# A change to a kernel

A Trainium2 kernel in raw Bass. Each change is traced through the code before it is run; then its result is given, and at the end why.

## The inputs

From the reference program:

~~~python
kernel_name = 'mk_macaron_d1_jaxref_r8_a52be8'
_drawn_inputs = setup_inputs
def setup_inputs(seed: int=0):
    np.random.seed(seed)
    _w = jnp.asarray
    def _L0_attn_setup():
        import jax, jax.numpy as jnp
        import numpy as np
        E = 256
        H = 3
        key = jax.random.key(seed)
        ks = jax.random.split(key, 6)
        B, N = (4, 256)
        x = jax.random.normal(ks[0], (B, N, E), dtype=jnp.float32)
        Wq = jax.random.normal(ks[1], (H, E, E), dtype=jnp.float32) * 0.02
        Wk = jax.random.normal(ks[2], (H, E, E), dtype=jnp.float32) * 0.02
        Wv = jax.random.normal(ks[3], (H, E, E), dtype=jnp.float32) * 0.02
        fc_w = jax.random.normal(ks[4], (E, E), dtype=jnp.float32) * 0.02
        fc_b = jax.random.normal(ks[5], (E,), dtype=jnp.float32) * 0.02
        return {'x': x, 'Wq': Wq, 'Wk': Wk, 'Wv': Wv, 'fc_w': fc_w, 'fc_b': fc_b}
    _L0_attn_in = _L0_attn_setup()
    def _L0_ffn_setup():
        import jax, jax.numpy as jnp
        import numpy as np
        B, S, H = (1, 128, 256)
        F = 128
        E = 16
        K = 2
        NS = 1
        ROUTE_SCALE = 1.0
        key = jax.random.key(seed)
        ks = jax.random.split(key, 8)
        def w(k, shape, fan_in):
            return jax.random.normal(k, shape, jnp.float32) * fan_in ** (-0.5)
        return {'hidden_states': jax.random.normal(ks[0], (B, S, H), jnp.float32), 'gate_w': w(ks[1], (H, E), H), 'expert_bias': jnp.zeros((E,), jnp.float32), 'shared_gate_w': w(ks[2], (H, F * NS), H), 'shared_up_w': w(ks[3], (H, F * NS), H), 'shared_down_w': w(ks[4], (F * NS, H), F * NS), 'experts_gate_up': w(ks[5], (E, H, 2 * F), H), 'experts_down': w(ks[6], (E, F, H), F)}
    _L0_ffn_in = _L0_ffn_setup()
    _d = {'L0_attn_x': _L0_attn_in['x'], 'L0_attn_Wq': _L0_attn_in['Wq'], 'L0_attn_Wk': _L0_attn_in['Wk'], 'L0_attn_Wv': _L0_attn_in['Wv'], 'L0_attn_fc_w': _L0_attn_in['fc_w'], 'L0_attn_fc_b': _L0_attn_in['fc_b'], 'L0_ffn_gate_w': _L0_ffn_in['gate_w'], 'L0_ffn_expert_bias': _L0_ffn_in['expert_bias'], 'L0_ffn_shared_gate_w': _L0_ffn_in['shared_gate_w'], 'L0_ffn_shared_up_w': _L0_ffn_in['shared_up_w'], 'L0_ffn_shared_down_w': _L0_ffn_in['shared_down_w'], 'L0_ffn_experts_gate_up': _L0_ffn_in['experts_gate_up'], 'L0_ffn_experts_down': _L0_ffn_in['experts_down']}
    _x0 = _d['L0_attn_x']
    _d['L0_attn_x'] = jax.random.normal(jax.random.fold_in(jax.random.key(seed), 1), (4, 512, 256), dtype=_x0.dtype)
    del _x0
    return _d
def setup_inputs(seed=0):
    import zlib
    import numpy as np
    out = dict(_drawn_inputs(seed))
    spreads = {'L0_ffn_expert_bias': (0.0, 0.1)}
    factors = {'L0_attn_Wq': 8.0,
     'L0_attn_Wk': 8.0,
     'L0_attn_Wv': 6.719,
     'L0_attn_fc_w': 7.094,
     'L0_attn_fc_b': 4.942}
    for name, (base, spread) in spreads.items():
        noise = np.random.default_rng([zlib.crc32(name.encode()), seed]).standard_normal(out[name].shape)
        drawn = base * np.exp(spread * noise) if base else spread * noise
        out[name] = jnp.asarray(drawn.astype(out[name].dtype))
    for name, factor in factors.items():
        out[name] = (out[name] * factor).astype(out[name].dtype)
    return out
~~~

## The kernel

This version passes the check below. Parts that the changes do not touch are left out, as marked.

~~~python
from contextlib import ExitStack
import numpy as np
import concourse.bass as bass
from concourse import mybir
F32 = mybir.dt.float32
F32R = mybir.dt.float32r
F16 = mybir.dt.float16
I32 = mybir.dt.int32
U32 = mybir.dt.uint32
ALU = mybir.AluOpType
ACT = mybir.ActivationFunctionType
AX = mybir.AxisListType.X
# ... lines 13 to 19 left out
def macaron(nc, x_in, w_pack, wq, wk, wv, fc_t, fc_b, gate, bias, pack, out):
    B, N, H = x_in.shape
    T = B * N
    NT = T // P
    TB = N // P
    KH = H // P
# ... lines 26 to 29 left out
    TOPK = 2
# ... lines 31 to 43 left out
    WCOLS = KH * 2 * F + H
# ... lines 45 to 58 left out
    NI = SLOT_TILES
    LATE_T = (B - 1) * TB
    FULL_TILES = (LATE_T * TOPK * P - E * (P - 1)) // P + 1
    EARLY_TILES = LATE_T * TOPK + E - 1
    TILES = (NI, NI)
    BASE = (0, NI)
    DONE = (NI, NI + NI)
# ... lines 66 to 80 left out
    BATCH_PAIRS = N // PAIR
# ... lines 82 to 98 left out
        on = sum(i in DVE_SPLITS for i in range(n + 1))
# ... lines 100 to 109 left out
    xT_dram = nc.dram_tensor("xT_dram", (B - 1, P, KH, N), F32, kind="Internal").ap()
    pe, act, dve, pool, sp = nc.tensor, nc.scalar, nc.vector, nc.gpsimd, nc.sync
    with ExitStack() as ctx:
# ... lines 113 to 121 left out
        with nc.sbuf_tensor("late_pair", [P, NT, TOPK, H], F32) as late_pair:
            pass
        with nc.sbuf_tensor("xn_all", [P, NT, H], F32) as xn_all, nc.sbuf_tensor("x_front", [P, 2, KH, N], F32R) as x_front:
            pass
        with (nc.sbuf_tensor("pick_lane", [P, len(pairs_of), P], F16) as pick_lane,
              nc.sbuf_tensor("pick_tile", [P, NT, TOPK, SLOT_TILES + 1], F16) as pick_tile):
# ... lines 128 to 130 left out
        xT = sbuf("xT", [P, 2, 2, KH, N], F32R)
        g_sp = sbuf("g_sp", [P, 2, KH, N], F32R)
        with nc.sbuf_tensor("stage_more", [P, 2048], F32) as stage_more:
            pass
        with nc.sbuf_tensor("xt_late", [P, 3, 2, KH, P], F32R) as xt_late:
            pass
        e_sp = sbuf("e_sp", [P, 2, 2, N], F32R)
# ... lines 138 to 140 left out
        route = sbuf("route", [P, 7, NT * E], F32)
# ... lines 142 to 144 left out
        before = sbuf("before", [P, P], F16)
# ... lines 146 to 182 left out
        softmax_row = sbuf("softmax_row", [P, 3, 2, 1], F32)
        row_max, row_sum, row_inv = (softmax_row[:, i] for i in range(3))
        bank = [ctx.enter_context(nc.psum_tensor(f"bank{i}", [P, BANK], F32)) for i in range(8)]
        fcb_sb = route[:, 6, 0:H]
        stages = [buf[:, i * WCOLS:(i + 1) * WCOLS] for buf in (stage, raw, stage_more) for i in range(2)]
        fold_in = [route[:, 0:4, :].rearrange("p (m k) h -> p m k h", m=2),
                   stage_more[:, 0:1024].rearrange("p (m k h) -> p m k h", m=2, k=KH)]
        late_flat = xn_all[:].rearrange("p t h -> p (t h)")
        late_rows = late_flat[:, 0:TB * ROW].rearrange("p (t w) -> p t w", t=TB)
        xn_late = [raw[:, at:at + H] for at in (2 * WCOLS, 2 * WCOLS + H)]
        pair_buf = stage[:].rearrange("p (i h) -> p i h", i=PAIRS)
        xt32 = [route[:, 4 + i, :].rearrange("p (k n) -> p k n", k=KH) for i in range(2)]
        front_x = [[x_front[:], xT[:, 1], xT[:, 0], g_sp[:]], [xT[:, 0], x_front[:], g_sp[:], xT[:, 1]]]
        shared_h = [xn[:].rearrange("p i h -> p (i h)"), raw[:, 2 * WCOLS:2 * WCOLS + N]]
# ... lines 197 to 202 stand in the diff
        y_buf = [pair_buf, raw[:, 0:Y_BUFS * H].rearrange("p (i h) -> p i h", i=Y_BUFS)]
        zero_rows = stage[:, ROWS * ROW:ROWS * ROW + ROW]
        slab_src = stage[:, 0:TB * ROW].rearrange("p (i h) -> p i h", i=TB)
        late_logits = bank[6][:, P:P + TB * E]
        addr, addr_i = tile_sb, lane[:].bitcast(I32)
        here = lane_no16[:].bitcast(F32).rearrange("p (t e) -> p t e", t=TB)
        h_buf = raw[:, 1792:2048].rearrange("p (i f) -> p i f", i=2)
        ht_rows = e_sp[:].rearrange("p a s n -> p (a s n)")[:, 12 * P:16 * P].rearrange("p (i s n) -> p i s n", s=2, n=P)
        xt_rings = [xT[:, 1].rearrange("p s k n -> p (s k n)")[:, 0:6 * KH * P].rearrange(
            "p (i s k n) -> p i s k n", s=2, k=KH, n=P), xt_late[:]]
        e32 = raw[:, 0:2 * N].rearrange("p (i n) -> p i n", i=2)
        XT_BANKS, GU_BANKS, HT_BANK, Y_BANKS, FRONT_BANK, SIDE_BANK = (0, 1), (2, 3), 4, (5, 7), 6, 7
        S_BANKS, G_BANKS, V_BANK, O_BANKS = (0, 1), (2, 6), 3, (4, 5)
        FIRST_T_BANKS, FIRST_G_BANKS, LATE_T_BANKS = (7, 0), (1, 7), (6, 4)
# ... lines 217 to 222 left out
        def tiles_by_expert(i, n=1):
            v = route[:, i:i + n, :].rearrange("p n (t e) -> p n t e", t=NT)
# ... lines 225 to 240 left out
        fixed_at = top8_at[:].rearrange("p t k -> p (t k)").bitcast(F32)
        tile_id = slot_i[:].rearrange("p k t -> p (k t)")
        list_le = fixed_at[:, 0:LISTED]
        list_part = fixed_at[:, LISTED:3 * LISTED].rearrange("p (i n) -> p i n", i=2)
        list_first, slab_full = tile_at[:, 0:LISTED + 1], shift[:]
        gather_f = gather_at[:].bitcast(F32)
        full_neg, in_full = gather_f[:, 0:E + 1], gather_f[:, E + 1:2 * E + 1]
        def logits_t(r, b):
            return bank[4 + b % 2 if r == 0 else 6][0:E, :]
        def late_score(r, b):
            return score_t[1 if r == 1 else b % 2]
        def rank_batch(b):
            return bank[SIDE_BANK if b < B - 1 else FRONT_BANK][:, 0:(TB + 1) * E].rearrange("p (t e) -> p t e", t=TB + 1)
        def o_tile(q):
# ... lines 255 to 268 stand in the diff
            return ((0, 1), (4, 5), (4, 5), (2, 3))[b]
        def g_bank(b, h, f):
            return FIRST_G_BANKS[f] if b == h == 0 else G_BANKS[f]
        s_zeroed, s_const, s_small, s_fcb = sem("s_zeroed"), sem("s_const"), sem("s_small"), sem("s_fcb")
        s_x = sems("s_x", B)
        s_stage = sems("s_stage", STAGES)
        s_whi, s_wlo_pool, s_wlo_dve = sem("s_whi"), sem("s_wlo_pool"), sem("s_wlo_dve")
        s_raw, s_fold, s_fold_hi, s_fold_lo = sems("s_raw", 2), sem("s_fold"), sem("s_fold_hi"), sem("s_fold_lo")
        s_stat, s_aggr, s_var, s_rstd = sems("s_stat", 3), sems("s_aggr", 3), sems("s_var", 3), sems("s_rstd", 3)
        s_xn_prev, s_xn_attn = sem("s_xn_prev"), sem("s_xn_attn")
        s_xn_out, s_xT, s_back = sem("s_xn_out"), sems("s_xT", 2), sems("s_back", B - 1)
        s_back_hi, s_back_lo = sem("s_back_hi"), sem("s_back_lo")
        s_prev_t, s_prev_copy, s_prev_router = sem("s_prev_t"), sem("s_prev_copy"), sem("s_prev_router")
        s_gate_hi, s_gate_lo, s_warm = sem("s_gate_hi"), sem("s_gate_lo"), sem("s_warm")
        s_front_var, s_front_pow, s_front_neg, s_front_rstd = (sem("s_front_var"), sem("s_front_pow"),
# ... lines 284 to 288 left out
        s_shi, s_slo, s_sy, s_ssink = sem("s_shi"), sem("s_slo"), sem("s_sy"), sem("s_ssink")
# ... lines 290 to 303 left out
        s_gu, s_silu, s_act = sem("s_gu"), sem("s_silu"), sem("s_act")
# ... lines 305 to 334 left out
        def pe_program():
# ... lines 336 to 420 left out
            def shared_gu(r, b):
                c = r * B + b
                x = front_x[r][b]
                if r == 0:
                    pe.wait_ge(s_pair_lo, (b + 1) * BATCH_PAIRS)
                elif b < B - 1:
                    pe.wait_ge(s_back_lo, b + 1)
                else:
                    pe.wait_ge(s_pair_lo, FRONT_PAIRS + BATCH_PAIRS)
                if c == 0:
                    pe.wait_ge(s_wlo_dve, 1)
                if r == 0 and b >= EARLY_SHARED:
                    pe.wait_ge(s_hT_lo, DONE[r])
                    pe.wait_ge(s_y_copy, DONE[r])
                    pe.wait_ge(s_act, DONE[r])
                elif r == 1 and b == 0:
                    pe.wait_ge(s_mix_add, LATE_T)
# ... lines 438 to 444 stand in the diff
                    if c == B and half == 1:
                        pe.wait_ge(s_mix_add, NT)
                    lhs = [[(w_hi, w_lo)[part][:, E * WCOLS + k * GU + half * F:E * WCOLS + k * GU + (half + 1) * F]
                            for part in range(2)] for k in range(KH)]
                    rhs = [[x[:, part, k, :] for part in range(2)] for k in range(KH)]
                    three_pass(bank[shared_banks(r, b)[half]][:], lhs, rhs).then_inc(done, 1)
            def shared_y(r, b, halves=(0, 1)):
                c = r * B + b
                pe.wait_ge(s_slo, c + 1)
                if r == 0 and b == 0:
                    pe.wait_ge(s_pair_lo, FRONT_PAIRS)
                if r == 0 and b >= EARLY_SHARED:
                    pe.wait_ge(s_xt_lo, DONE[r])
                at = E * WCOLS + KH * GU
                for q in range(2 * halves[0], 2 * halves[-1] + 2):
                    if q % 2 == 0 and r == 0 and b == 2:
                        pe.wait_ge(s_ssink, 2 * c - 1 + q // 2)
                    m = three_pass(bank[shared_y_banks(r, b)[q // 2]][:, q % 2 * H:(q % 2 + 1) * H],
                                   [[shared_turned(r, b)[:, part, q * P:(q + 1) * P] for part in range(2)]],
                                   [[w_hi[:, at:at + H], w_lo[:, at:at + H]]])
                    if q % 2 == 1:
                        m.then_inc(s_sy, 1)
# ... lines 467 to 542 left out
            def first_g(f, n):
# ... lines 544 to 550 left out
                rhs = [[xT[:, 0, part, k, at] for part in range(2)] for k in range(KH)]
# ... lines 552 to 566 left out
            def ffn(r, between, lo=0, hi=NI):
                base = BASE[r]
                xt_ring = xt_rings[r]
                weights, expert = {}, {}
                def pick_weights(j):
                    late = r == 1 and j >= FULL_TILES
                    i = j - lo
# ... lines 574 to 582 left out
                again = r == 1 and lo > 0
                for s in range(lo, hi + LAG):
                    d, g, v = s - LAG, s - 1, s - H_LAG
                    if lo <= v < hi:
                        pe.wait_ge(s_act, base + v + 1)
                        if base + v > 0:
                            pe.wait_ge(s_hT_lo, base + v)
                        if v == 0 and r == 0:
                            pe.wait_ge(s_ssink, 2 * EARLY_SHARED)
                        elif v == 0:
                            pe.wait_ge(s_mix_add, NT)
                        if r == 1 and v == 0:
                            pe.wait_ge(s_pair_lo, FRONT_PAIRS + BATCH_PAIRS)
                        pe.transpose(bank[HT_BANK][:, 0:P], h_buf[:, v % 2, :], ident[:]).then_inc(s_hT, 1)
                    if s < hi:
                        pe.wait_ge((s_row_late if r == 1 else s_row)[s % ROWS], row_value(s))
                        if s < 2:
                            if r == 0:
                                pe.wait_ge(s_ssink, 2)
                            else:
                                pe.wait_ge(s_exp, U - 1 + s)
                        elif again and s < lo + 2:
                            pe.wait_ge(s_ssink, 2 * B + 3 + s - lo)
                        turn(bank[XT_BANKS[s % 2]], row_buf[r][:, s % ROWS, 0:H]).then_inc(s_xt, 1)
# ... lines 607 to 623 stand in the diff
                            pe.wait_ge(s_wlo_dve, splits_by(g + 1, True))
                        pe.wait_ge(s_xt_lo, base + g + 1)
                        lhs = [[xt_ring[:, g % 3, part, k, :] for part in range(2)] for k in range(KH)]
                        rhs = [[weights[g](part, k * GU, GU) for part in range(2)] for k in range(KH)]
                        three_pass(bank[GU_BANKS[g % 2]][:, 0:GU], lhs, rhs).then_inc(s_gu, 1)
                        if g + 1 < hi:
                            weights[g + 1] = pick_weights(g + 1)
                    if d >= lo:
                        w = weights.pop(d)
                        if v >= hi:
                            pe.wait_ge(s_hT_lo, base + d + 1)
                        if d > 1:
                            pe.wait_ge(s_y_copy, base + d - 1)
                        elif d == 1 and r == 0:
                            pe.wait_ge(s_score, 1)
                        elif d == 0 and r == 1:
                            pe.wait_ge(s_ssink, 2 * B + 2)
# ... lines 641 to 644 left out
            def make_g(b, h, f):
# ... lines 646 to 653 left out
                elif n == KH:
                    pe.wait_ge(s_ssink, 2 * B)
                pe.wait_ge(s_g_lo, n - 1)
                lhs = [[a_sp[:, part, h, k, f * P:(f + 1) * P] for part in range(2)] for k in range(KH)]
                rhs = [[xT[:, b % 2, part, k, :] for part in range(2)] for k in range(KH)]
                three_pass(bank[G_BANKS[f]][:], lhs, rhs).then_inc(s_g, 1)
            def attn_scores(u, b, h, i):
# ... lines 661 to 665 left out
                for k in range(KH):
                    pe.wait_ge(s_g_lo, 2 * (b * HEADS + h) + k + 1)
                    lhs = [[xT[:, b % 2, part, k, keys] for part in range(2)]]
# ... lines 669 to 671 left out
            def attn_values(u, b, h, m):
# ... lines 673 to 675 left out
                else:
                    pe.wait_ge(s_ssink, 2 * B)
                pe.wait_ge(s_fold_lo, HEADS + h + 1)
                lhs = [[xT[:, b % 2, part, k, keys] for part in range(2)] for k in range(KH)]
                rhs = [[b_sp[:, part, h, k, :] for part in range(2)] for k in range(KH)]
                three_pass(bank[V_BANK][:, 0:H], lhs, rhs).then_inc(s_v, 1)
            def mix(w):
# ... lines 683 to 687 left out
                if w == 0:
                    pe.wait_ge(s_ssink, 2 * (B - 1))
                elif first:
# ... lines 691 to 708 left out
                        yield
                    pack_table(False)
                    yield
            def late_front(s):
                if s == 1:
                    late_turn(0)
                    late_turn(1)
                elif s == 2:
                    front_router(1, B - 1)
                elif s == 3:
                    turn_scores(1, B - 1)
                    shared_y(1, 0)
                    rank_again(B - 1)
                elif s == 6:
# ... lines 723 to 730 stand in the diff
            for b in range(1, B):
                front_turn(2 * b)
                front_router(0, b - 1)
                front_turn(2 * b + 1)
                if b > 1:
                    turn_scores(0, b - 2)
            turn_scores(0, B - 2)
            front_router(0, B - 1)
            turn_scores(0, B - 1)
            rank_tokens(0, False)
            rank_tokens(0, True)
            shared_gu(0, 0)
            shared_gu(0, 1)
            pack_experts(0)
            index_tokens(0)
            shared_y(0, 0)
            folded = iter(range(len(folds)))
            def between1(s):
                if s == 1:
                    shared_y(0, 1)
                if s in FOLD_STEPS:
                    fold(next(folded))
            ffn(0, between1)
            shared_gu(0, 2)
            shared_gu(0, 3)
            fold(next(folded))
            shared_y(0, 2)
            shared_y(0, 3)
# ... lines 759 to 771 left out
                    for f in range(KH):
                        make_g(nxt[0], nxt[1], f)
                if u == 0:
                    attn_values(u, b, h, m)
                attn_scores(u, b, h, m)
                if late is not None:
                    mix(late)
                side_pieces(u, b, attn_side, ffn_side)
                if u > 0:
                    attn_values(u, b, h, m)
                if u == LAST_FOLD_UNIT:
                    fold(next(folded))
                side_pieces_late(u, b, ffn_side)
            run(ffn_side[B - 1])
            for w in MIXED_LATER:
# ... lines 787 to 799 stand in the diff
            act.dma_start(bias_sb[:], bias).then_inc(s_small, 16)
            def split_weight(n):
                cols = slice(order[n] * WCOLS, (order[n] + 1) * WCOLS)
                act.wait_ge(s_stage[PLACE[n]], 16 * stage_turn(n))
                act.copy(w_hi[:, cols], stages[PLACE[n]]).then_inc(s_whi, 1)
            def prev_front(b):
                for q in range(TB + 2):
                    if 1 <= q <= TB:
                        t = b * TB + q - 1
                        act.wait_ge(s_prev_t, t + 1)
                        if t >= 2:
                            act.wait_ge(s_prev_router, t - 1)
                            act.wait_ge(s_xT[t % 2], 16 * (t // 2))
                        act.copy(xt32[t % 2], bank[SIDE_BANK][:, 0:KH * P].rearrange(
                            "p (k n) -> p k n", k=KH)).then_inc(s_prev_copy, 1)
# ... lines 815 to 836 left out
            def front_sigmoid(r, b):
# ... lines 838 to 841 left out
                elif r == 1:
# ... lines 843 to 850 left out
            def shared_silu(r, b):
                c = r * B + b
                act.wait_ge(s_sg, c + 1)
                if c >= 2:
                    act.wait_ge(s_slo, c - 1)
                if r == 0 and b >= EARLY_SHARED:
                    act.wait_ge(s_hT, DONE[r])
                if r == 0 and b == 1:
                    act.wait_ge(s_score_t, B)
                elif r == 1 and b % 2 == 1:
                    act.wait_ge(s_score_t, B + 1)
                elif r == 1:
                    act.wait_ge(s_g, 2 * B * HEADS)
                act.activation(shared_gated(r, b), bank[shared_banks(r, b)[0]][:], ACT.Silu).then_inc(s_ssilu, 1)
            def shared_hi(r, b):
# ... lines 866 to 869 left out
                elif c > 0:
# ... lines 871 to 880 left out
            def first_hi(n):
# ... lines 882 to 885 left out
                act.copy(xT[:, 0, 0, :, n * PAIR:(n + 1) * PAIR],
                         bank[FIRST_T_BANKS[n]][:].rearrange("p (k n) -> p k n", k=KH)).then_inc(s_first_hi, 1)
            def attn_front(b):
                for _ in range(TB + 1):
                    yield
                for q in range(TB + 1):
                    if q > 0:
# ... lines 893 to 897 left out
                        elif b == 1 and q == 1:
                            act.wait_ge(s_gu, NI)
                        act.copy(xT[:, b % 2, 0, :, (q - 1) * P:q * P],
# ... lines 901 to 903 left out
            def ffn(r, between, lo=0, hi=NI, mid=lambda s: None):
                base = BASE[r]
                xt_ring = xt_rings[r]
                for s in range(lo, hi + LAG):
                    d, g, v = s - LAG, s - 1, s - H_LAG
                    if lo <= v < hi:
                        act.wait_ge(s_hT, base + v + 1)
                        if v >= 2:
                            act.wait_ge(s_y, base + v - 1)
                        elif r == 1:
                            act.wait_ge(s_o, U)
                        act.copy(ht_rows[:, v % 2, 0], bank[HT_BANK][:, 0:P]).then_inc(s_hT_hi, 1)
                    if s < hi:
                        act.wait_ge(s_xt, base + s + 1)
                        if s >= 3:
                            act.wait_ge(s_gu, base + s - 2)
                        elif r == 1:
                            act.wait_ge(s_o, U if s == 2 else U - 1)
                        act.copy(xt_ring[:, s % 3, 0], bank[XT_BANKS[s % 2]][:, 0:KH * P].rearrange(
                            "p (k n) -> p k n", k=KH)).then_inc(s_xt_hi, 1)
                    mid(s)
                    if lo <= g < hi:
                        act.wait_ge(s_gu, base + g + 1)
                        if g >= 2:
                            act.wait_ge(s_hT, base + g - 1)
                        elif r == 0:
                            act.wait_ge(s_slo, EARLY_SHARED)
                        else:
                            act.wait_ge(s_prev_t, LATE_T)
                        act.activation(h_buf[:, g % 2, :], bank[GU_BANKS[g % 2]][:, 0:F], ACT.Silu).then_inc(s_silu, 1)
                    if d >= lo:
                        act.wait_ge(s_y, base + d + 1)
                        if r == 0 and d in (0, 3):
                            act.wait_ge(s_wlo_dve, splits_by(14 + d // 3, True))
                        if d >= Y_BUFS:
                            if r == 0:
                                act.wait_ge(s_y_out[d % Y_BUFS], y_out_value[d - Y_BUFS])
                            else:
                                act.wait_ge(s_pair[d % Y_BUFS], y_put_value[d - Y_BUFS])
                        elif r == 1:
                            act.wait_ge(s_e_lo, U)
                        act.copy(y_buf[r][:, d % Y_BUFS, :], bank[Y_BANKS[d % 2]][:, 0:H]).then_inc(s_y_copy, 1)
                    between(s)
# ... lines 947 to 954 left out
                    yield
                yield from prev_front(b - 1)
            def table_of(function, n):
                act.wait_ge(s_warm, n)
                act.activation(row_sum[:, 0], minus_half[:, 0:1], function).then_inc(s_warm, 1)
            def late_front(s):
                if s == 0:
                    shared_silu(1, 0)
                elif s == 1:
                    front_hi(1, FRONT_PAIRS - 2)
                    front_hi(1, FRONT_PAIRS - 1)
                elif s == 4:
                    back_hi(1)
                elif s == 5:
# ... lines 969 to 976 stand in the diff
                    table_of(ACT.Sigmoid, 3)
                    front_sigmoid(1, B - 1)
                    table_of(ACT.Silu, 4)
                    keep_score(1)
            act.wait_ge(s_zeroed, 1)
            act.activation(score[:, 0, 0:1], minus_half[:, 0:1], ACT.Sigmoid).then_inc(s_warm, 1)
            act.wait_ge(s_small, 32)
            act.copy(gate_sp[:, 0], gate_raw[:]).then_inc(s_gate_hi, 1)
            split_weight(0)
            split_weight(1)
            front_norm(0)
            front_norm(1)
            front_hi(0, 0)
            front_hi(0, 1)
# ... lines 991 to 1010 left out
            shared_silu(0, 0)
            for n in LOADED[8:11]:
                split_weight(n)
            shared_silu(0, 1)
# ... lines 1015 to 1023 left out
            ffn(0, between1)
            shared_silu(0, 2)
            shared_silu(0, 3)
# ... lines 1027 to 1064 left out
                               accum_out=row_sum[:, i, :]).then_inc(s_exp, 1)
                if u > 0:
                    split_e(u)
                act.wait_ge(s_v, u + 1)
                act.wait_ge(s_inv_sum, u + 1)
                if u == 0:
                    act.wait_ge(s_sy, 2 * B)
                act.mul(v_sp[:, i, 0, :], bank[V_BANK][:, 0:H], row_inv[:, i, :]).then_inc(s_v_hi, 1)
                if u == 0:
                    split_e(u)
                if u == LAST_FOLD_UNIT:
                    fold_split(next(folded))
                side_pieces_late(u, b, ffn_side)
            run(ffn_side[B - 1])
            act.wait_ge(s_inv_sum, U)
# ... lines 1080 to 1088 stand in the diff
                act.dma_start(out_rows[q], x_sb[:, q, :]).then_inc(s_out, 16)
        def dve_program():
            routed = 0
            def chained(instruction):
                nonlocal routed
                routed += 1
                instruction.then_inc(s_route, 1)
                dve.wait_ge(s_route, routed)
            def split_weight(n):
                cols = slice(order[n] * WCOLS, (order[n] + 1) * WCOLS)
                dve.wait_ge(s_whi, LOADED.index(n) + 1)
                dve.tensor_tensor(w_lo[:, cols], stages[PLACE[n]], w_hi[:, cols].bitcast(F32),
                                  ALU.subtract).then_inc(s_wlo_dve, 1)
            def norm_stats(k, t):
                dve.bn_stats(stats[:, t // TB % 3, t % TB, :], x_sb[:, t, :]).then_inc(s_stat[k], 1)
# ... lines 1104 to 1146 left out
            def shared_mul(r, b):
                c = r * B + b
                up = bank[shared_banks(r, b)[1]][:]
                dve.wait_ge(s_ssilu, c + 1)
                dve.wait_ge(s_su, c + 1)
                dve.tensor_tensor(up, up, shared_gated(r, b), ALU.mult).then_inc(s_smul, 1)
            def shared_lo(r, b):
                dve.wait_ge(s_shi, r * B + b + 1)
                dve.tensor_tensor(shared_turned(r, b)[:, 1], bank[shared_banks(r, b)[1]][:], shared_turned(r, b)[:, 0].bitcast(F32),
                                  ALU.subtract).then_inc(s_slo, 1)
            def shared_sink(r, b, halves=(0, 1)):
                c = r * B + b
                for half in halves:
                    rows = x_sb[:, b * TB + 2 * half:b * TB + 2 * half + 2, :]
                    dve.wait_ge(s_sy, 2 * c + half + 1)
                    if r == 0:
                        dve.wait_ge(s_row_norm, (b + 1) * TB)
                    else:
                        dve.wait_ge(s_mix_add, (b + 1) * TB)
                        dve.wait_ge(s_row_norm, NT + TB)
                    dve.scalar_tensor_tensor(out=rows, in0=bank[shared_y_banks(r, b)[half]][:].rearrange("p (i h) -> p i h", i=2), scalar=0.5,
                                             in1=rows, op0=ALU.mult, op1=ALU.add).then_inc(s_ssink, 1)
            def choose(r, t0, t1):
# ... lines 1170 to 1176 left out
                elif t1 == NT:
# ... lines 1178 to 1241 left out
            def tile_table(late):
# ... lines 1243 to 1263 left out
                chained(dve.tensor_scalar(ends[:], ends[:], float(FULL_TILES * P), None, ALU.min))
                yield
                chained(dve.tensor_scalar(tile_of[:, 2:3], tile_start, float((FULL_TILES - 1) * P), None, ALU.min))
# ... lines 1267 to 1275 left out
            def list_rest():
# ... lines 1277 to 1288 left out
                chained(dve.tensor_scalar(rounded[:, 0:1], rounded[:, 0:1], float(FULL_TILES * P), None, ALU.add))
# ... lines 1290 to 1299 left out
                dve.tensor_scalar(tile_of[:, 2:3], tile_start, float(FULL_TILES * P), None, ALU.add).then_inc(s_route, 1)
# ... lines 1301 to 1363 left out
            def routing_weights(r, t0, t1):
# ... lines 1365 to 1367 left out
                elif t1 == NT:
# ... lines 1369 to 1391 left out
            def combine(t):
                for k in range(TOPK):
# ... lines 1394 to 1399 left out
                    else:
                        dve.wait_ge(s_ssink, t // 2 + 1)
# ... lines 1402 to 1404 left out
            def combine_two(t0):
                for k in range(TOPK):
                    for t in (t0, t0 + 1):
                        if k == 0:
                            dve.wait_ge(*pairs_loaded[t])
                            dve.wait_ge(s_ssink, 2 * B + t // 2 + 1)
# ... lines 1411 to 1427 left out
            def first_lo(n):
                at = slice(n * PAIR, (n + 1) * PAIR)
                dve.wait_ge(s_first_hi, n + 1)
                dve.tensor_tensor(xT[:, 0, 1, :, at],
                                  bank[FIRST_T_BANKS[n]][:].rearrange("p (k n) -> p k n", k=KH),
                                  xT[:, 0, 0, :, at].bitcast(F32), ALU.subtract).then_inc(s_first_lo, 1)
            def first_front():
                first_combine(0)
                shared_lo(0, 2)
# ... lines 1437 to 1439 left out
                shared_lo(0, 3)
# ... lines 1441 to 1445 left out
                shared_sink(0, 2, (0,))
                first_rows(1)
                shared_sink(0, 2, (1,))
                shared_sink(0, 3, (0,))
                first_lo(1)
                shared_sink(0, 3, (1,))
            def attn_front(b):
# ... lines 1453 to 1462 left out
                for q in range(TB + 1):
                    t = b * TB + q
                    if q > 0:
                        dve.wait_ge(s_attn_hi, t - TB)
                        dve.tensor_tensor(xT[:, b % 2, 1, :, (q - 1) * P:q * P],
                                          bank[SIDE_BANK][:, 0:KH * P].rearrange("p (k n) -> p k n", k=KH),
                                          xT[:, b % 2, 0, :, (q - 1) * P:q * P].bitcast(F32),
# ... lines 1470 to 1481 left out
            def ffn(r, between, lo=0, hi=NI, mid=lambda s: None):
                base = BASE[r]
                xt_ring = xt_rings[r]
                for s in range(lo, hi + LAG):
                    g, v = s - 1, s - H_LAG
                    if r == 1 and s < hi:
                        keep_id(s)
                    if lo <= v < hi:
                        dve.wait_ge(s_hT_hi, base + v + 1)
                        dve.tensor_tensor(ht_rows[:, v % 2, 1], bank[HT_BANK][:, 0:P],
                                          ht_rows[:, v % 2, 0].bitcast(F32), ALU.subtract).then_inc(s_hT_lo, 1)
                    if s < hi:
                        dve.wait_ge(s_xt_hi, base + s + 1)
                        dve.tensor_tensor(xt_ring[:, s % 3, 1],
                                          bank[XT_BANKS[s % 2]][:, 0:KH * P].rearrange("p (k n) -> p k n", k=KH),
                                          xt_ring[:, s % 3, 0].bitcast(F32), ALU.subtract).then_inc(s_xt_lo, 1)
                    mid(s)
                    if lo <= g < hi:
                        dve.wait_ge(s_silu, base + g + 1)
                        dve.tensor_tensor(h_buf[:, g % 2, :], h_buf[:, g % 2, :], bank[GU_BANKS[g % 2]][:, F:GU],
                                          ALU.mult).then_inc(s_act, 1)
                    between(s)
# ... lines 1504 to 1554 left out
            def late_front():
# ... lines 1556 to 1559 left out
                shared_mul(1, 0)
# ... lines 1561 to 1566 left out
                shared_sink(1, 0)
                yield
                yield from tile_table(True)
                write_table(True)
                yield
                back_lo(1)
                yield
                back_lo(2)
                while True:
                    yield
            def late_score_front(s):
                if s == 2:
                    shared_lo(1, 0)
                    run(choose(1, LATE_T, NT))
            def late_shared(s):
                if s == 9:
                    run(routing_weights(1, 0, LATE_T))
                elif s == 10:
# ... lines 1585 to 1592 stand in the diff
            chained(dve.tensor_copy(slab_to[:], slab_at[:]))
            chained(dve.tensor_scalar(tile_at[:], tile_at[:], float(P), ROUND, ALU.mult, ALU.add))
            chained(dve.tensor_copy(expert_nos[0], expert_no[:]))
            chained(dve.tensor_copy(lane_nos[0], lane_no16[:]))
            chained(dve.tensor_copy(unrounds[0], unround[:]))
            front_stats(0)
            split_weight(0)
            front_stats(1)
            dve.wait_ge(s_gate_hi, 1)
            dve.tensor_tensor(gate_sp[:, 1], gate_raw[:], gate_sp[:, 0].bitcast(F32), ALU.subtract).then_inc(s_gate_lo, 1)
            split_weight(1)
            front_stats(2)
            front_lo(0, 0)
            front_stats(3)
# ... lines 1607 to 1620 left out
            shared_mul(0, 0)
# ... lines 1622 to 1625 left out
            shared_mul(0, 1)
            shared_lo(0, 0)
            indexed(0)
            run(routing_weights(0, 0, NT))
            shared_sink(0, 0)
            shared_lo(0, 1)
            folded = iter(range(len(folds)))
            def between1(s):
                if s == 1:
                    shared_sink(0, 1)
# ... lines 1636 to 1639 left out
            ffn(0, between1)
            shared_mul(0, 2)
            shared_mul(0, 3)
# ... lines 1643 to 1666 left out
                dve.wait_ge(s_v_hi, u + 1)
                dve.scalar_tensor_tensor(out=v_sp[:, i, 1, :], in0=bank[V_BANK][:, 0:H], scalar=row_inv[:, i, :],
                                         in1=v_sp[:, i, 0, :].bitcast(F32), op0=ALU.mult,
                                         op1=ALU.subtract).then_inc(s_v_lo, 1)
                if u == LAST_FOLD_UNIT:
                    fold_split(len(folds) - 1)
                side_pieces_late(u, b, ffn_side)
                slab_side(u, b, 1)
            run(ffn_side[B - 1])
            for w in MIXED_LATER:
                attn_out(w)
            measure(B - 1)
            late_side = late_front()
            def between2(s):
# ... lines 1681 to 1701 stand in the diff
            for t in range(LATE_T, NT, 2):
                combine_two(t)
        def pool_program():
            pool.memset(ident[:], 0.0)
            pool.memset(before[:], 1.0)
            pool.memset(minus_half, -0.5)
            pool.iota(expert_no[:], [[1, E]], base=0, channel_multiplier=0, allow_small_or_imprecise_dtypes=True)
            pool.iota(lane_no16[:], [[-1, P]], base=0, channel_multiplier=0, allow_small_or_imprecise_dtypes=True)
            pool.iota(tile_start, [[0, 1]], base=0, channel_multiplier=P, allow_small_or_imprecise_dtypes=True)
            pool.memset(rounded[:], ROUND)
            pool.memset(half_tile[:], (P - 1) / 2.0 / P)
            pool.memset(unround[:], -ROUND)
            pool.iota(tile_at[:], [[1, SLOT_TILES + 1]], base=0, channel_multiplier=0,
                      allow_small_or_imprecise_dtypes=True)
# ... lines 1716 to 1802 left out
            def scatter_y(j):
                pool.wait_ge(s_y_copy, BASE[1] + j + 1)
# ... lines 1805 to 1843 left out
            def ffn():
                for n in range(NI):
                    if n == FIRST_ROWS:
                        split_weight(LAST_SPLIT)
                    load(n)
# ... lines 1849 to 1859 left out
            ffn()
# ... lines 1861 to 1884 left out
        def sp_program():
# ... lines 1886 to 1898 left out
            def store_batch(b):
                sp.wait_ge(s_row_norm, (b + 1) * TB)
                sp.dma_start(xn_dram[b * N:(b + 1) * N, :].rearrange("(t p) h -> p t h", p=P),
                             xn_all[:, b * TB:(b + 1) * TB, :]).then_inc(s_xn_out, 16)
            def reload_batch(b):
# ... lines 1904 to 1906 left out
                elif b == 1:
# ... lines 1908 to 1920 left out
            def load_fold(n):
# ... lines 1922 to 1925 left out
                elif n == 1:
# ... lines 1927 to 1933 left out
            def load_row(n, rows):
                late = n >= FULL_TILES
                i = n - FULL_TILES if late else n
# ... lines 1937 to 1949 left out
                if n >= ROWS:
                    sp.wait_ge(s_xt, BASE[1] + n - ROWS + 1)
                    sp.wait_ge(s_id, n - ROWS + 1)
                sp.dma_start(row_buf[1][:, n % ROWS, :], slab_dram[bass.ds(rows["at"][i % PER_LOAD], P), :]).then_inc(
                    s_row_late[n % ROWS], 16)
            def clear_rest():
                sp.wait_ge(s_zero_at, 1)
                sp.wait_ge(s_zeros, 3)
                sp.dma_start(slab_dram[E * SLAB:E * SLAB + P, :], zero_rows).then_inc(s_zero, 16)
                for e in range(E):
                    if e % PER_LOAD == 0:
                        _, clear["at"] = nc.values_load_multi_w_load_instructions(
                            zero_at[0:1, e:e + PER_LOAD], engines=[mybir.EngineType.SP], min_val=0,
                            max_val=E * SLAB - P, skip_runtime_bounds_check_because=IN_SLAB)
                    sp.dma_start(slab_dram[bass.ds(clear["at"][e % PER_LOAD], P), :], zero_rows).then_inc(s_zero, 16)
            def load_pair(t):
                if t in (0, LATE_T):
# ... lines 1967 to 1973 stand in the diff
                    s = d + LAG
                    if d == 0:
                        for s0 in range(LAG):
                            between(s0)
                    sp.wait_ge(s_y_copy, d + 1)
                    sp.dma_start(y_dram[d * P:(d + 1) * P, :], y_buf[0][:, d % Y_BUFS, :]).then_inc(
                        s_y_out[d % Y_BUFS], 16)
                    between(s)
            def attn_front(b):
                for q in range(2 * TB + 3):
                    yield
            def previous_front(b):
                yield
                yield
# ... lines 1988 to 2017 left out
            ffn(between1)
# ... lines 2019 to 2033 left out
            for n in range(ROWS + 3, FULL_TILES):
                load_row(n, rows)
            clear_rest()
            for n in range(FULL_TILES, NI):
# ... lines 2038 to 2047 left out
def kernel(L0_attn_x, L0_attn_Wq, L0_attn_Wk, L0_attn_Wv, L0_attn_fc_w, L0_attn_fc_b, L0_ffn_gate_w,
# ... lines 2049 to 2052 left out
    shared_gu = np.concatenate([L0_ffn_shared_gate_w, L0_ffn_shared_up_w], axis=1)[None]
    gate_up = np.concatenate([L0_ffn_experts_gate_up, shared_gu])
# ... lines 2055 to 2079 left out
~~~

## The check

Each version is built for the chip and then run in the instruction-level simulator with its race detector on. The run must end, and the outputs must be finite and agree with the reference within bounds. A version can fail by a data race, a semaphore race, a deadlock, NaN or inf, wrong values, a read of memory that it has not written, or a refusal by the build. The simulator fills memory that was never written with NaN and refuses most reads of bytes that still belong to an earlier tile.

## Change 1, to the kernel above

~~~diff
--- before.py
+++ after.py
@@ -197,6 +197,8 @@
         late_h = late_flat[:, 3 * N:4 * N]
         shared_hT = v_sp[:].rearrange("p i s h -> p (i s h)").rearrange("p (s n) -> p s n", s=2)
         late_hT = a_sp[:].rearrange("p s a k h -> p (s a k h)")[:, 4 * N:6 * N].rearrange("p (s n) -> p s n", s=2)
+        tail_flat = xT[:, 0].rearrange("p s k n -> p (s k n)")
+        tail_hT, tail_h = tail_flat[:, 0:2 * N].rearrange("p (s n) -> p s n", s=2), route[:, 0:2, :].rearrange("p i n -> p (i n)")
         score_t = [route[0:E, 4:6, :].rearrange("p i n -> p (i n)"), xn[0:E].rearrange("p i h -> p (i h)")]
         first_xn = raw[:, 0:TB * H].rearrange("p (t h) -> p t h", t=TB)
         row_buf = [raw[:, 0:1024].rearrange("p (i h) -> p i h", i=ROWS), stage[:, 0:ROWS * ROW].rearrange("p (i h) -> p i h", i=ROWS)]
@@ -255,14 +257,14 @@
             return bank[O_BANKS[q // 2]][:, (q % 2) * H:(q % 2 + 1) * H]
         def shared_banks(r, b):
             if r == 1:
-                return ((7, 5), (1, 0), (3, 2), (0, 1))[b]
+                return ((7, 5), (1, 0), (2, 3), (0, 1))[b]
             if b >= EARLY_SHARED:
                 return (0, 1) if b % 2 else (2, 3)
             return (0, 1) if b == 0 else (4, 5)
         def shared_turned(r, b):
-            return late_hT if r == 1 and b % 2 == 0 else shared_hT
+            return shared_hT if r == 0 or b % 2 else late_hT if b == 0 else tail_hT
         def shared_gated(r, b):
-            return late_h if r == 1 and b % 2 == 0 else shared_h[0 if r == 1 else b % 2]
+            return shared_h[b % 2 if r == 0 else 0] if r == 0 or b % 2 else late_h if b == 0 else tail_h
         def shared_y_banks(r, b):
             if r == 1:
                 return shared_banks(r, b)
@@ -438,7 +440,7 @@
                 elif r == 1 and b == 1:
                     pe.wait_ge(s_xt_lo, BASE[1] + FULL_TILES)
                 elif r == 1 and b == 2:
-                    pe.wait_ge(s_act, BASE[1] + FULL_TILES)
+                    pe.wait_ge(s_act, DONE[1])
                 elif r == 1:
                     pe.wait_ge(s_xt_lo, DONE[1])
                 for half, done in ((0, s_sg), (1, s_su)):
@@ -607,17 +609,13 @@
                     if lo <= g < hi:
                         if g == lo:
                             weights[g] = pick_weights(g)
-                            if again:
-                                pe.wait_ge(s_ssink, 2 * B + 5)
-                            elif r == 1:
+                            if r == 1 and not again:
                                 pe.wait_ge(s_g_lo, 2 * B * HEADS)
-                            else:
+                            elif r == 0:
                                 pe.wait_ge(s_wlo_pool, splits_by(LAST_SPLIT - 1, False))
                                 pe.wait_ge(s_weights, 1)
                         if r == 1 and g == 1:
                             pe.wait_ge(s_v_lo, U)
-                        if again and g == lo + 1:
-                            pe.wait_ge(s_ssink, 2 * B + 6)
                         if r == 0 and g + 1 == LAST_SPLIT:
                             pe.wait_ge(s_wlo_pool, splits_by(LAST_SPLIT, False))
                         if r == 0 and g + 1 in LATE_SPLITS.values():
@@ -723,8 +721,6 @@
                     pack_table(True)
                 elif s == 9:
                     shared_gu(1, 1)
-                elif s == 10:
-                    shared_gu(1, 2)
             pe.wait_ge(s_const, 1)
             front_turn(0)
             front_turn(1)
@@ -787,13 +783,11 @@
                 mix(w)
             shared_gu(1, 0)
             ffn(1, late_front, 0, FULL_TILES)
-            def open_late(s):
-                if s == FULL_TILES:
-                    shared_y(1, 2, (1,))
             shared_y(1, 1)
-            shared_y(1, 2, (0,))
-            ffn(1, open_late, FULL_TILES)
+            ffn(1, lambda s: None, FULL_TILES)
+            shared_gu(1, 2)
             shared_gu(1, 3)
+            shared_y(1, 2)
             shared_y(1, 3)
         def act_program():
             act.dma_start(gate_raw[:], gate.rearrange("(k p) e -> p k e", p=P)).then_inc(s_small, 16)
@@ -969,8 +963,6 @@
                     back_hi(2)
                 elif s == 9:
                     shared_silu(1, 1)
-                elif s == 10:
-                    shared_silu(1, 2)
             def late_score_front(s):
                 if s == 2:
                     shared_hi(1, 0)
@@ -1080,9 +1072,10 @@
             table_of(ACT.Silu, 2)
             ffn(1, late_front, 0, FULL_TILES, late_score_front)
             shared_hi(1, 1)
+            ffn(1, lambda s: None, FULL_TILES)
+            shared_silu(1, 2)
+            shared_silu(1, 3)
             shared_hi(1, 2)
-            ffn(1, lambda s: None, FULL_TILES)
-            shared_silu(1, 3)
             shared_hi(1, 3)
             for q in range(LATE_T):
                 act.wait_ge(s_comb, combined(q))
@@ -1585,8 +1578,6 @@
                     shared_mul(1, 1)
                     run(routing_weights(1, LATE_T, NT))
                 elif s == 11:
-                    shared_mul(1, 2)
-                elif s == 12:
                     shared_lo(1, 1)
             dve.wait_ge(s_const, 1)
             chained(dve.tensor_scalar(slab_at[:], expert_no[:], float(SLAB), None, ALU.mult))
@@ -1681,21 +1672,17 @@
                 next(late_side)
                 late_shared(s)
             ffn(1, between2, 0, FULL_TILES, late_score_front)
-            shared_lo(1, 2)
             shared_sink(1, 1)
-            def open_late(s):
-                if s == FULL_TILES:
-                    shared_sink(1, 2, (0,))
-            def open_mid(s):
-                if s == FULL_TILES + 1:
-                    shared_sink(1, 2, (1,))
-            ffn(1, open_late, FULL_TILES, mid=open_mid)
+            ffn(1, lambda s: None, FULL_TILES)
             for t in range(0, TB, 2):
                 combine_two(t)
+            shared_mul(1, 2)
             shared_mul(1, 3)
+            shared_lo(1, 2)
             for t in range(TB, 2 * TB, 2):
                 combine_two(t)
             shared_lo(1, 3)
+            shared_sink(1, 2)
             for t in range(2 * TB, LATE_T, 2):
                 combine_two(t)
             shared_sink(1, 3)
@@ -1967,7 +1954,7 @@
                     for i, value in enumerate(put_by(EARLY_TILES if t == 0 else NI)):
                         sp.wait_ge(s_pair[i], value)
                 if t == 0:
-                    sp.wait_ge(s_ssink, 2 * B + 6)
+                    sp.wait_ge(s_ssink, 2 * B + 4)
                 sp.dma_start(late_pair[:, t], pair_rows[t]).then_inc(pairs_loaded[t][0], 16)
             def ffn(between):
                 for d in range(NI):
~~~

### Trace

**Step 1. The hunks.**
- Views: `tail_hT` is the first 2N floats of `xT[:, 0]`. `tail_h` is `route[:, 0:2]`.
- `shared_banks(1, 2)` changes from (3, 2) to (2, 3). `shared_turned` and `shared_gated` send (1, 2) to the tail views.
- PE `shared_gu(1, 2)` waits `s_act` for `DONE[1]`.
- PE `ffn` loses the waits `s_ssink` 2B+5 and 2B+6.
- PE `late_front` loses `shared_gu(1, 2)`. The PE tail becomes gu2, gu3, y2, y3 after the second `ffn`.
- ACT: silu2 leaves step 10, and silu2, silu3, hi2, hi3 follow the second `ffn`.
- DVE: mul2 leaves step 11 and `shared_lo(1, 1)` moves from 12 to 11. lo2, sink2 and mul2 move past the second `ffn`.
- SP: `load_pair(0)` waits `s_ssink` 2B+4 instead of 2B+6.

**Step 2. Constants.** B=4, N=512, H=256, P=128, NT=16, TB=4, E=16. LATE_T=12. FULL_TILES = (3072-2032)//128+1 = 9. The gather tables give SLOT_TILES, whose line is left out; T·TOPK/P+E-1 would be 47. EARLY_TILES=39.

**Step 3. PSUM banks 2 and 3.** Can gu2 write while a GU reader is still busy? The wait `s_act >= DONE[1]` means that every `tensor_tensor` reading `bank[GU_BANKS]` has finished. Each one follows `s_silu`, so the ACT reads are done too. gu3 writes banks 0 and 1 behind `s_xt_lo >= DONE[1]`. y2 overwrites banks 2 and 3 behind `s_slo >= 7`, which comes after silu2, mul2, hi2 and lo2. The banks are ordered.

**Step 4. The removed waits.** They kept the expert GU matmul off banks 2 and 3 while y2 was being drained. y2 is no longer there. For g=9 (bank 3) the previous user is g=7, and the first `ffn` waited `s_act` v+1 for v up to 8 before its transposes. The remaining wait `2 * B + 3 + s - lo` gives 11 at s=9 (bank 1) and 12 at s=10 (bank 0). Those are the two halves of sink(1, 1), whose banks are (1, 0), and DVE issues that sink before its second `ffn`. Nothing is missing here.

**Step 5. `shared_lo(1, 1)` at step 11.** The old step 12 must have run, so LAG is at least 4. At s=11 DVE now blocks on `s_shi >= 6`, which ACT gives in `shared_hi(1, 1)` after its loop. Does ACT at s=12 need anything from DVE at s=12? g=11 is out of range. v = 12-H_LAG is in range only for H_LAG of 4 or more, and PE's use of `s_hT_lo` base+v in place of d+1 requires H_LAG below LAG. With LAG=4 there is no DVE work for v at s=12. ACT's y copy for d=8 needs `s_y`, and of DVE's counts PE needs only `s_hT_lo` 9, which was posted earlier. No cycle shows.

**Step 6. Tail order, semaphore by semaphore.** silu2 (c=6) waits `s_sg` 7 and `s_slo` 5. silu3 waits `s_sg` 8 and `s_slo` 6. PE issues gu2 and gu3 before y2. DVE runs combine 0..3, which need `s_ssink` 9 and 10 and the pair loads, then mul2, mul3, lo2. y2 needs `s_slo` 7 and sink2 needs `s_sy` 13 and 14. combine 8 and 10 need `s_ssink` 13 and 14, which are now issued before them. combine 12 and 14 need 15 and 16, after sink3. `load_pair(0)` needs 12, which sink(1, 1) gives before the second `ffn`. No deadlock is seen. The waits of `shared_hi` for c > 0 are partly left out.

**Step 7. `load_pair(0)` earlier.** `late_pair` is opened and closed first, so it shares bytes with `xn_all` (floats 0..4095) and `x_front` (4096..6143). It has 16·2·256 = 8192 floats. Tiles 0..11 cover the old `late_h` (1536..2047) and `x_front`. After the change only b=0 uses `late_h` and `late_hT`, and the last to read `x_front` is gu(1, 1). Sink count 12 is behind both. For tiles 0..11 the lower count is enough.

**Step 8. What do tiles 12..15 of `late_pair` cover?** They are floats 6144..8191 of the region. Lines 128 to 130 are left out and come directly before `xT = sbuf("xT", ...)`. `late_hT` starts at 4N of `a_sp`, exactly where `late_h`, 3N:4N of `late_flat`, ends, which fits `a_sp` beginning at the region's base. By their indexing, `a_sp` and `b_sp` are 2·3·2·256 = 3072 floats each, together 6144, which is exactly `xn_all` plus `x_front`. If those two are what the gap allocates, `xT` starts at float 6144 and `xT[:, 0]`, 2·2·512 = 2048 floats, is precisely `late_pair[:, 12:16]`. The placement is inferred from sizes, as its lines are unseen.

**Step 9. Is that overlap ordered?** Before the change, `xT[:, 0]` in this phase was only read by gu(1, 0), long before sink count 14. Now `shared_hi(1, 2)` writes `tail_hT` (floats 0..1023 of `xT[:, 0]`, hence tiles 12 and 13), `shared_lo(1, 2)` writes its second half, and y2 reads it. `load_pair(12)` waits only for `put_by(NI)` on `s_pair`; the `s_ssink` wait is under `if t == 0`. The last scatter needs `s_y_copy` 94, given by ACT just before silu2. From that point the scatter and the load run on one chain, and gu2, silu2, mul2, hi2, lo2, y2 on another. No printed wait joins them: `s_ssink` 12 predates all of tail batch 2. Queue order on SP adds nothing towards PE or ACT. The DMA write into `late_pair[:, 12]` would therefore be unordered with the writes and reads of `tail_hT`.

**Step 10. `tail_h` in `route[:, 0:2]`.** silu2 follows `s_act` 94 through PE, and so follows the DVE routing work issued at steps 9 and 10. Whether a later combine reads those columns stands in left-out lines. `fcb_sb` is row 6 and `xt32` rows 4 and 5, so neither meets it. Operands are fp32 in SBUF with PSUM input on ACT and DVE, which is legal. No semaphore's increment order changes, since `s_sg`, `s_su`, `s_slo` and `s_sy` each still come from one engine in order of c.

**Step 11. Weighing.** Banks, counts and the absence of a cycle all hold. The riskiest new access is `tail_hT` in `xT[:, 0]`. The printed sizes place it under tiles 12 and 13 of `late_pair`, and the load of those tiles waits on nothing from the tail of batch 2. The forecast is a data race between the pair load and the `shared_hi`, `shared_lo` or y2 accesses. The remaining doubt is the unseen placement and the unseen calls near the end of `sp_program`.

Verdict before the run: it fails with a data race (chance of passing: 36 in 100).

### Result

The version failed with a data race.

~~~text
RaceCondition: Single-core race (core 0)
WRITE(late_pair) without proper synchronization with prior op READ(xT) which is DVE instruction #972, but this WRITE is only synchronized with DVE instructions through #961. The current op is SDMA packets on HWDGE queue of SP (qSPDynamicHW) engines 0,1,2,3,4,5,6,7,8,9,10,11,12,13,14,15 (#176 on engine 0).
Prior Instruction I-12084 : DVE TensorTensor wait:S[s_shi]>=7 out=[dt.float32r@xT_set+512:[[4096, 128], [1, 512]]] in=[dt.float32@bank3_set:[[512, 128], [1, 512]], dt.float32@xT_set:[[4096, 128], [1, 512]]] op=AluOpType.subtract  update:S[s_slo]++1
Current Instruction I-1817 :  SP DMACopy wait:S[s_pair5]>=192 out=[dt.float32@late_pair_set+6144:[[8192, 128], [256, 2], [1, 256]]] in=[dt.float32@pair_dram_set+393216:[[256, 128], [524288, 2], [1, 256]]] queue=qSPDynamicHW mode=Copy oob_is_err=True cce_op=AluOpType.bypass single_packet=False ant_dge_precooked=True  update:S[s_stage2]+=16
~~~

## Trying a fix

Step 9 found it. `late_pair` at 6144 is tile 12; DVE #972 is `shared_lo(1, 2)` reading `tail_hT`. The load is ordered only through DVE #961. It needs `s_ssink` 14, which follows that read and y2; waiting at `LATE_T` keeps tiles 0..11 early.

~~~diff
--- before.py
+++ after.py
@@ -1956,4 +1956,6 @@
                 if t == 0:
                     sp.wait_ge(s_ssink, 2 * B + 4)
+                elif t == LATE_T:
+                    sp.wait_ge(s_ssink, 2 * B + 6)
                 sp.dma_start(late_pair[:, t], pair_rows[t]).then_inc(pairs_loaded[t][0], 16)
             def ffn(between):
~~~

Count 14 is posted by the second half of `shared_sink(1, 2)`, after hi2, lo2 and both halves of y2. Before it DVE needs only pair tiles 0..7, so no cycle arises if SP issues loads in ascending order, which is likely but rests on unseen calls. The same queue then holds tile 13 back too. The remaining doubt is a second race, in `route` or a shared load semaphore. Chance of passing: 85 in 100.

The patched version passed the check.

The pass confirms the cause, and the check finds no second fault; the patched version was not run on a chip. It cures the fault, and tiles 12 to 15 again wait for the count that `load_pair(0)` awaited before the change. "It needs `s_ssink` 14" is too strong: `s_sy` 14, posted by y2, already follows its reads and those of `shared_lo(1, 2)`. This, like the forecast, takes the loads to be issued in ascending order, by calls that are left out.

## Why change 1 failed

A write must be ordered after every earlier access to its bytes; for a DMA write after a compute engine's access, that takes a chain of semaphore waits when another engine issues the DMA, as SP does here. The race detector enforces this. Before the change, the `s_ssink` wait for 2B+6 under `if t == 0` stood ahead of all the pair loads, if tile 0 is loaded first, and the shared pass of `(1, 2)` kept nothing in `xT[:, 0]`. A chip could be harmed: by the Trainium skill's page "DMA: Bandwidth & Descriptors" the DMA engines themselves wait on no semaphore, and any wait is made by the issuing sequencer before dispatch, so the load could overwrite `tail_hT` before DVE or PE reads it (not run).

The trace in hindsight. Steps 8 and 9 decided it. Step 9 is loosely worded in one place: "`shared_hi(1, 2)` writes `tail_hT` (floats 0..1023 of `xT[:, 0]`" gives the extent of the whole view, not of that write. The pieces are two planes of 512: the high part fills 0 to 511, and `shared_lo` writes from 512. Step 8's placement rested on left-out lines, and the message's offsets support it. The value 94 in step 9 rests on NI = 47, inferred in step 2. Step 5 leaned on an unseen `LAG`. The patched version keeps `tail_h` in `route[:, 0:2]` and the new tail order, so the doubts of steps 5, 6 and 10 are settled for the simulator.

To carry over. When a scratch view moves into a buffer that shares bytes with an earlier closed tensor, map its floats onto that tensor and check what orders each access to them, by DMA or by engine, not only what orders the first load.
